# A change to a kernel

A Trainium2 kernel in raw Bass for eight cores. Each change is traced through the code before it is run; then its result is given, and at the end why.

## The inputs

From the reference program:

~~~python
kernel_name = 'mk_seq_preln_d2_jaxref_1024_c0d6e6'
~~~

The reference program's inputs, by name, type and shape, before any split over the cores:

~~~text
L0_attn_x: float32 [16, 2048, 1024]
L0_attn_W_dq: float32 [1024, 256]
L0_attn_W_uq: float32 [256, 1024]
L0_attn_W_dkv: float32 [1024, 256]
L0_attn_W_uk: float32 [256, 1024]
L0_attn_W_uv: float32 [256, 1024]
L0_attn_W_o: float32 [1024, 1024]
L0_ffn_gate_w: float32 [1024, 8]
L0_ffn_gate_b: float32 [8]
L0_ffn_expert_w: float32 [8, 1024, 1024]
L0_ffn_expert_b: float32 [8, 1024]
L1_attn_ln_gamma: float32 [1024]
L1_attn_ln_beta: float32 [1024]
L1_attn_W_qkv: float32 [3072, 1024]
L1_attn_b_qkv: float32 [3072]
L1_attn_W_out: float32 [1024, 1024]
L1_attn_b_out: float32 [1024]
L1_ffn_Wq: float32 [1024, 1024]
L1_ffn_Wk: float32 [1024, 1024]
L1_ffn_Wv: float32 [1024, 1024]
L1_ffn_Wo: float32 [1024, 1024]
L1_ffn_Ws1: float32 [1024, 256]
L1_ffn_bs1: float32 [256]
L1_ffn_Ws2: float32 [256, 1]
L1_ffn_bs2: float32 [1]
~~~

## The kernel

This version passes the check below. Parts that the changes do not touch are left out, as marked.

~~~python
import math
import numpy as np
import concourse.bass as bass
import concourse.mybir as mybir
from concourse.bass_utils import run_bass_kernel_spmd
F32 = mybir.dt.float32
BF16 = mybir.dt.bfloat16
AF = mybir.ActivationFunctionType
ALU = mybir.AluOpType
AX = mybir.AxisListType
S = 2048
DM = 1024
# ... lines 13 to 15 left out
NE = 8
GS = 16
NT = S // 128
EPS = 1e-5
# ... lines 20 to 63 left out
    for hp in range(8):
# ... lines 65 to 95 left out
P0, P1, P2, P3, P4, P5, P6, P_END = (0, 16384, 32768, 40960, 53248, 59392,
                                     63488, 67584)
WOUT_SPLIT = 6
LAG = 1
SUM_LAG = 3
class Ev:
    def __init__(self, sem, n, by=1, off=0):
        self.sem, self.n, self.by, self.off = sem, n, by, off
    def upto(self, seq, i):
        return (seq * self.n + self.off + i + 1) * self.by
class Eng:
# ... lines 107 to 110 left out
        self.order = nc.alloc_semaphore(name + "_order")
        self.n = 0
    def wait_ge(self, ev, seq, i):
        self._at_least(ev.sem, ev.upto(seq, i))
    def after(self, n):
        self._at_least(self.order, n)
# ... lines 117 to 123 left out
    def go(self, ins):
        if self.held is not None:
            ins._wait_ge(*self.held)
            self.held = None
        return ins
    def own(self, ins):
        self.go(ins).then_inc(self.order)
        self.n += 1
        return self.n
    def dma(self, dst, src, ev):
        if self.held is not None:
            self.e.wait_ge(*self.held)
            self.held = None
        self.e.dma_start(dst, src).then_inc(ev.sem, 16)
class Plan:
    def __init__(self, causal, mm_k, mm_v, run):
        self.slots = []
        for hp in range(8):
# ... lines 142 to 153 left out
        for i in full:
            kt = self.slots[i][2]
            if kt % run:
                self.adds[i] = len(self.adds)
            if kt % run == run - 1:
                self.sums_at[i + SUM_LAG].append((self.n_runs, i))
                for j in range(run):
# ... lines 161 to 169 stand in the diff
        def proj(hp):
            k = [(("k", hp, q), j, mm_k, 1.0)
# ... lines 172 to 174 left out
            if hp == 0:
                pair, t0, t1 = 0, 0, 16
            elif hp % 2 == 1:
                pair, t0, t1 = hp // 2 + 1, 0, 8 if hp < 7 else 0
            else:
                pair, t0, t1 = hp // 2, 8, 16
            v = [(("v", pair, t), j, 2 * mm_v, 0.5)
                 for t in range(t0, t1, 2) for j in range(2 * mm_v)]
            nk = [(("nk", hp, 0), j, 4, 0.25) for j in range(4)]
            nq = [(("nq", hp, 0), j, 4, 0.25) for j in range(4)]
            nb = [(("nb", hp, 0), j, 2, 1.0 - 0.75 * j) for j in range(2)]
            h = len(v) // 2
            return k + q[:2 * mm_k] + nk + q[2 * mm_k:] + v[:h] + nq + v[h:] + nb
        def take(units, into, i):
            u = units.pop(0)
            g, j, m, cost = u
# ... lines 191 to 222 stand in the diff
        self.n_groups = len(self.order)
class Core:
    def __init__(self, nc, n_seq):
# ... lines 226 to 233 left out
        self.bn = a("bn", [128, 4 * 12], F32).ap()
        self.mv = a("mv", [128, NT * 2], F32).ap()
        self.lnv = a("lnv", [128, NT * 2], F32).ap()
        self.rs = a("rs", [128, NT * 2], F32).ap()
        self.hs = a("hs", [128, NT * 2], F32).ap()
        self.cst = a("cst", [128, 8], F32).ap()
# ... lines 240 to 253 left out
        self.psb = self.ps.bitcast(BF16)
# ... lines 255 to 267 left out
        self.out_d = nc.dram_tensor("out", [n_seq, S, DM], F32,
                                    kind="ExternalOutput").ap()
        self.plan = (Plan(True, 2, 2, 2), Plan(False, 8, 8, 4))
        self.rows_d = nc.dram_tensor("row_sums", [2, 2, 512], F32).ap()
        self.events()
    def ev(self, name, n, by=1):
        return Ev(self.nc.alloc_semaphore(name), n, by)
    def two(self, name, n0, n1, by=1):
        sem = self.nc.alloc_semaphore(name)
        return Ev(sem, n0 + n1, by), Ev(sem, n0 + n1, by, n0)
    def events(self):
        ev, two = self.ev, self.two
# ... lines 280 to 282 left out
        self.d_blo = d("blo")
# ... lines 284 to 290 stand in the diff
        self.d_w1o = d("w1o")
# ... lines 292 to 297 left out
        p0, p1 = self.plan
        self.t_sc = two("scores", p0.n, p1.n)
        self.t_ex = two("exps", p0.n, p1.n)
        self.t_cx = two("contexts", p0.n, p1.n)
# ... lines 302 to 309 left out
        self.t_cn = two("ctx_scaled", 32, 32)
        self.t_fl = two("fill", p0.n_groups, p1.n_groups)
        self.t_fe = two("fill_out", p0.n_groups, p1.n_groups)
        self.t_sq = two("squares", 64, 64)
        self.t_m8 = two("norm_cols", 16, 16)
        self.t_gv = two("guard_sq", 8, 8)
# ... lines 316 to 322 stand in the diff
        self.c_be = ev("c_be", 1)
        self.c_g, self.c_gf = ev("c_gate", 16), ev("c_gate_read", 4)
        self.c_gl, self.c_ge = ev("c_logit", 4), ev("c_gexp", 4)
        self.c_w = ev("c_w", 4)
        self.c_w16, self.c_wt, self.c_wtv = ev("c_w16", 4), ev("c_wt", 4), ev("c_wtv", 4)
        self.c_x, self.c_xe = ev("c_expert", 256), ev("c_expert_add", 256)
# ... lines 329 to 335 stand in the diff
        self.f_gt, self.f_gtv = ev("f_gt", 2), ev("f_gtv", 2)
        self.f_h, self.f_ss = ev("f_h", 1), ev("f_ss", 1)
# ... lines 338 to 346 left out
    def pl(self, off, w, p0=0, p1=128):
        return self.pool[p0:p1, off:off + w]
    def plf(self, off, w, p0=0, p1=128):
        return self.poolf[p0:p1, off // 2:off // 2 + w]
# ... lines 351 to 354 left out
    def x(self, t, c0=0, w=DM):
        return self.xres[:, t * DM + c0:t * DM + c0 + w]
    @staticmethod
    def kbuf(hp):
        return P3 + (hp % 2) * 2048
# ... lines 360 to 365 stand in the diff
    def acc(self, L, r):
# ... lines 367 to 373 left out
    def sp_row_sums(self, sp, s, L):
        for g in range(32):
# ... lines 376 to 384 left out
            if g:
                sp.wait_ge(self.t_cn[L], s, g - 1)
# ... lines 387 to 423 left out
    def pool_bv(self, po, s, pair):
        p1 = self.plan[1]
        if pair >= 2:
            po.wait_ge(self.t_fe[1], s, p1.groups[("v", pair - 2, 14)])
        else:
            po.wait_ge(self.t_fe[1], s - 1, p1.groups[("v", pair + 2, 14)])
        h = (pair % 2) * 256
        po.dma(self.bvb[:, h:h + 256],
               self.d["b_l1v"][0][pair * 256:pair * 256 + 256]
               .partition_broadcast(128), self.d_bv[pair % 2])
    def pool_program(self, e):
        po = Eng(self.nc, e, "gpsimd")
        po.dma(self.auxb, self.d["aux_b"], self.d_auxb)
        p1 = self.plan[1]
        for s in range(self.n_seq):
            po.wait_ge(self.f_s, s - 1, 31)
# ... lines 440 to 459 stand in the diff
                    po.dma(self.pl(P4 + (hp % 2) * 2048, 2048),
                           self.d["w_l1qk"][hp + 2], self.d_wqk[hp % 2])
                if hp % 2 == 0 and hp < 6:
                    pair = hp // 2
                    po.wait_ge(self.t_fl[1], s, p1.groups[("v", pair, 14)])
                    po.dma(self.pl(P4 + 4096, 2048), self.d["w_l1v"][pair + 1],
                           self.d_wv)
                    self.pool_bv(po, s, pair + 1)
# ... lines 468 to 476 stand in the diff
            po.dma(self.pl(P1 + 14336, 2048), self.d["aux_e"], self.d_exm)
# ... lines 478 to 486 left out
    def transp8(self, pe, bank, src):
        for c in range(8):
            ins = pe.go(pe.e.matmul(self.bankb(bank, 128, c * 128),
                                    src[:, c * 128:c * 128 + 128], self.idb,
                                    start=True, stop=True, is_transpose=True))
        return ins
# ... lines 493 to 525 left out
    def pe_fill(self, pe, s, L, unit, wide=False):
        (kind, n, m), j, end = unit
# ... lines 528 to 530 left out
        if j == 0:
            if f >= 2:
                pe.wait_ge(self.t_fe[L], s, f - 2)
# ... lines 534 to 540 stand in the diff
                w = P1 + (10240 if kind == "k" else 8192)
                src = P1 + (4096 if kind == "k" else 0)
# ... lines 543 to 546 left out
                rhs = self.pl(src + j * 2048 + qb * 512, 512)
# ... lines 548 to 554 stand in the diff
            ins = self.pe_halves(pe, self.bank(b), lhsT, rhs, j == 0, end, wide)
        elif kind == "v":
            pair, t = n, m
            k = 2 if L == 0 else 8
            h, c = j // k, j % k
            if L == 0:
# ... lines 561 to 564 left out
                rhs = self.pl(P1 + 12288 + c * 1024 + pair * 256, 256)
# ... lines 566 to 577 stand in the diff
                start=True, stop=True, tile_position=(0, 32 * j)))
        elif kind == "nb":
# ... lines 580 to 584 left out
        else:
            t, oh = n, m
            if j == 0:
                pe.wait_ge(self.d_w0o if L == 0 else self.d_w1o, s, 0)
                pe.wait_ge(self.t_cn[L], s, (WOUT_SPLIT - 1) * 4 + t // 4)
# ... lines 590 to 595 left out
    def pe_scores(self, pe, s, L, i):
        plan = self.plan[L]
        hp, qb, kt, nkt, r, c0 = plan.slots[i]
# ... lines 599 to 604 left out
        else:
            pe.wait_ge(self.c_xe, s, 255)
        pe.wait_ge(self.t_fe[L], s, plan.groups[("q", hp, 3)])
# ... lines 608 to 623 left out
    def pe_sums(self, pe, s, L, g, src, c0, start, stop):
        if start:
            if g:
                pe.wait_ge(self.t_zc[L], s, g - 1)
# ... lines 628 to 635 stand in the diff
                self.bank(5, w, c0, 64 * h, 64 * h + 64), self.ones[:, 0:64],
# ... lines 637 to 639 left out
    def pe_contexts(self, pe, s, L, i):
        plan = self.plan[L]
        hp, qb, kt, nkt, r, c0 = plan.slots[i]
# ... lines 643 to 657 stand in the diff
                self.bank(4, w, c0, 64 * h, 64 * h + 64),
                self.pl(self.vbuf(pair) + kt * 256 + (hp % 2) * 128 + h * 64, 64),
# ... lines 660 to 664 left out
        ins.then_inc(self.t_cx[L].sem)
    def pe_run_sums(self, pe, s, L, i):
        plan = self.plan[L]
        for r, j in plan.sums_at[i]:
            hp, qb, kt, nkt = plan.slots[j][0:4]
            pe.wait_ge(self.t_ad[L], s, plan.adds[j])
            self.pe_sums(pe, s, L, hp * 4 + qb, self.acc(L, r), 0,
                         kt == plan.run - 1, kt == nkt - 1
                         ).then_inc(self.t_sm[L].sem)
# ... lines 674 to 679 stand in the diff
            for u in plan.pre[i]:
                self.pe_fill(pe, s, L, u)
# ... lines 682 to 689 left out
            if begins:
                self.pe_contexts(pe, s, L, i - LAG)
        for i in range(plan.n + LAG, plan.n + 8):
# ... lines 693 to 700 stand in the diff
        def wo2(t):
            for oh in range(2):
                if t:
                    pe.wait_ge(self.c_woa, s, 2 * (t - 1) + oh)
                else:
                    pe.wait_ge(self.t_ex[0], s, p0.n - 1)
                pe.wait_ge(self.t_cn[0], s, 28 + t // 4)
# ... lines 708 to 713 left out
        def transposes(t):
            if t == 0:
                pe.wait_ge(self.t_fe[0], s, p0.n_groups - 1)
            else:
                pe.wait_ge(self.c_thv, s, t - 1)
            pe.wait_ge(self.c_hi, s, t)
            self.transp8(pe, 6, self.pl(P5 + (t % 2) * 1024, 1024)
                         ).then_inc(self.c_th.sem)
            if t:
                pe.wait_ge(self.c_tlv, s, t - 1)
            pe.wait_ge(self.c_lo, s, t)
            self.transp8(pe, 7, self.pl(P5 + 2048 + (t % 2) * 1024, 1024)
                         ).then_inc(self.c_tl.sem)
        def gate(t):
            b, j = 4 + (t // 4) % 2, t % 4
            if j == 0:
                if t >= 8:
                    pe.wait_ge(self.c_gf, s, t // 4 - 2)
                else:
                    pe.wait_ge(self.t_ce[0], s, 31)
            pe.wait_ge(self.s_gw, 0, 0)
            pe.wait_ge(self.c_tlv, s, t)
            pe.wait_ge(self.c_thv, s, t)
            for c in range(8):
                pe.go(pe.e.matmul(self.bank(b, 16, j * 16),
                                  self.pl(P1 + c * 2048 + t * 128, 128),
                                  self.gw[:, c * 16:c * 16 + 16],
                                  start=c == 0, stop=False))
            for c in range(8):
                ins = pe.go(pe.e.matmul(self.bank(b, 8, j * 16),
                                        self.pl(lot(t) + c * 128, 128),
                                        self.gw[:, c * 16:c * 16 + 8],
                                        start=False, stop=c == 7))
# ... lines 747 to 753 stand in the diff
                        pe.wait_ge(self.c_xe, s, i - 2)
                    else:
                        pe.wait_ge(self.t_ex[0], s, p0.n - 1)
                else:
                    b = i % 4
                    if i < 36:
                        pe.wait_ge(self.c_xe, s, 30 + i % 2)
# ... lines 761 to 772 stand in the diff
            bank = 4 + q % 2
            pe.wait_ge(self.c_gf, s, 2 + q % 2)
            pe.wait_ge(self.c_wtv, s, q - 2) if q >= 2 else None
# ... lines 776 to 782 left out
        def bias(t):
            for nh in range(2):
                if t:
                    pe.wait_ge(self.c_ba, s, 2 * (t - 1) + nh)
# ... lines 787 to 789 left out
                pe.wait_ge(self.c_be, s, 0)
                pe.wait_ge(self.c_wtv, s, t // 4)
                pe.go(pe.e.matmul(self.bank(6 + nh),
                                  self.pl(wt16 + t * 128, 128, 0, 16),
                                  self.pl(be16 + nh * 512, 512, 0, 16),
                                  start=True, stop=True)).then_inc(self.c_b.sem)
        lag = 8
# ... lines 797 to 826 stand in the diff
        gtb, qt, kt, vg = P5, P5 + 1024, P5 + 2048, P5 + 3072
        at, o2, sq = P1, P1 + 4096, P1 + 6144
        ctg, exm = P4 + 4096, P1 + 14336
        p1 = self.plan[1]
        for k in range(NT + 3):
            if k < NT:
                for oh in range(2):
                    if k:
                        pe.wait_ge(self.f_woa, s, 2 * (k - 1) + oh)
                    else:
                        pe.wait_ge(self.t_ex[1], s, p1.n - 1)
                    pe.wait_ge(self.s_brow, 0, 0)
                    pe.wait_ge(self.t_cn[1], s, 28 + k // 4)
# ... lines 840 to 952 left out
    def act_program(self, e):
        ac = Eng(self.nc, e, "scalar")
        ac.wait_ge(self.s_cst, 0, 1)
        for s in range(self.n_seq):
            self.act_pre(ac, s)
            self.act_attention(ac, s, 0)
# ... lines 959 to 964 stand in the diff
        ln = self.lnv.rearrange("p (w t) -> p w t", w=2)[:, which, 2 * g:2 * g + 2]
        rs = self.rs[:, which * NT + 2 * g:which * NT + 2 * g + 2]
        n = ac.own(ac.e.activation(ln.unsqueeze(2), var, AF.Ln,
                                   bias=self.cst[:, which:which + 1],
                                   scale=1.0 if which == 0 else float(1.0 + EPS)))
        ac.after(n)
        ins = ac.go(ac.e.activation(rs, ln, AF.Exp, bias=0.0, scale=-0.5))
        if out is not None:
            ins.then_inc(out.sem)
# ... lines 974 to 1006 left out
        ac.go(ac.e.activation(v, w, AF.Exp, bias=0.0, scale=0.5)
              ).then_inc(self.t_gr[L].sem)
    def act_attention(self, ac, s, L):
        plan = self.plan[L]
        self.act_guard(ac, s, L, 0)
        for i in range(plan.n):
# ... lines 1013 to 1016 left out
            at = self.pl(P5 + (i % 4) * 1024, 1024).rearrange(
                "p (h c) -> p h c", h=2)
            if i >= 4:
                ac.wait_ge(self.t_cx[L], s, i - 4)
# ... lines 1021 to 1025 left out
            ac.go(ac.e.activation(at[:, :, c0:512], src, AF.Exp,
                                  bias=self.negc[:, hp % 2:hp % 2 + 1],
                                  scale=1.0)).then_inc(self.t_ex[L].sem)
            if i in plan.guard_at:
                self.act_guard(ac, s, L, plan.guard_at[i])
    def act_experts(self, ac, s):
# ... lines 1032 to 1038 stand in the diff
                ac.go(ac.e.copy(
# ... lines 1040 to 1057 stand in the diff
                    self.gt[:, 32:64].rearrange("p (t n) -> p t n", n=8),
                    self.gt[:, 0:32].rearrange("p (t n) -> p t n", n=8),
                    AF.Exp, bias=0.0, scale=1.0)).then_inc(self.c_ge.sem)
        for q in range(4):
            ac.wait_ge(self.c_wt, s, q)
            b = 4 + q % 2
# ... lines 1064 to 1071 stand in the diff
                for c in range(8):
# ... lines 1073 to 1079 stand in the diff
                ins.then_inc(self.u_ev.sem)
            if g < 8:
# ... lines 1082 to 1084 left out
    def act_groups(self, ac, s):
        gt = self.gt
        qt, kt, vg = P5 + 1024, P5 + 2048, P5 + 3072
        at, rz, o2, sq = P1, P1 + 2048, P1 + 4096, P1 + 6144
# ... lines 1089 to 1092 left out
        ac.go(ac.e.activation(self.plf(sq, 128), self.bank(5, 128), AF.Exp,
                              bias=gt[:, 2:3], scale=1.0)).then_inc(self.f_pe.sem)
        ac.wait_ge(self.f_g, s, NT - 1)
        for i, (dst0, sc) in enumerate(((qt, 0.125), (kt, 1.0))):
            for hh in range(2):
                ac.wait_ge(self.f_qk, s, 2 * i + hh)
                ac.go(ac.e.activation(self.pl(dst0 + hh * 512, 512),
                                      self.bank(2 * i + hh), AF.Copy, bias=0.0,
                                      scale=sc)).then_inc(self.f_qkv.sem)
# ... lines 1102 to 1126 left out
        dv = Eng(self.nc, e, "vector")
# ... lines 1128 to 1157 left out
    def dve_stats(self, dv, g, out):
        for t in (2 * g, 2 * g + 1):
            b = self.bn[:, (t % 4) * 12:(t % 4) * 12 + 12]
            dv.own(dv.e.bn_stats(b[:, 0:6], self.x(t, 0, 512)))
            n = dv.own(dv.e.bn_stats(b[:, 6:12], self.x(t, 512, 512)))
            dv.after(n)
            ins = dv.go(dv.e.bn_aggr(self.mv[:, 2 * t:2 * t + 2], b))
        ins.then_inc(out.sem)
    def dve_apply(self, dv, t, dst, which, out):
        dv.go(dv.e.tensor_scalar(
            dst, self.x(t), self.mv[:, 2 * t:2 * t + 1],
            self.rs[:, which * NT + t:which * NT + t + 1],
            ALU.subtract, ALU.mult)).then_inc(out.sem)
# ... lines 1171 to 1181 left out
        p1 = self.plan[L]
# ... lines 1183 to 1198 left out
        (kind, n, m), j, end = unit
        plan = self.plan[L]
# ... lines 1201 to 1245 left out
        elif kind in ("nk", "nq"):
# ... lines 1247 to 1275 left out
        plan = self.plan[L]
        if i not in plan.adds:
            return
        hp, qb, kt = plan.slots[i][0:3]
# ... lines 1280 to 1298 left out
        plan = self.plan[L]
# ... lines 1300 to 1309 left out
    def dve_scale(self, dv, s, L, g):
        hp, qb = g // 4, g % 4
        qc = P0 if L == 0 else P1
        dv.wait_ge(self.t_ce[L], s, g)
        dv.wait_ge(self.d_rb[L], s, 2 * g + 1)
        dv.go(dv.e.tensor_tensor(
            self.pl(qc + hp * 2048 + qb * 512, 512), self.cc(L, g), self.wide(L),
            ALU.mult)).then_inc(self.t_cn[L].sem)
    def dve_attention(self, dv, s, L):
        plan = self.plan[L]
# ... lines 1320 to 1322 left out
        ends = {i: s[0] * 4 + s[1] for i, s in enumerate(plan.slots)
# ... lines 1324 to 1336 stand in the diff
                    self.dve_fill(dv, s, L, u)
# ... lines 1338 to 1340 left out
                self.dve_guard(dv, s, L, plan.guard_at[i - 1])
# ... lines 1342 to 1349 stand in the diff
        g = self.gt
        def wo2(t):
            for oh in range(2):
                dv.wait_ge(self.t_fe[0], s, p0.groups[("w", t, oh)])
                dv.wait_ge(self.c_wo, s, 2 * t + oh)
# ... lines 1355 to 1379 stand in the diff
            bh = self.pl(be16, 1024, 0, 16)
# ... lines 1381 to 1388 left out
            dv.go(dv.e.scalar_tensor_tensor(bh, bh, self.mhl[0:16, 0:1], blo,
                                            ALU.mult, ALU.add)
                  ).then_inc(self.c_be.sem)
        def gating(q):
# ... lines 1393 to 1429 left out
            dv.go(dv.e.tensor_tensor(w, l, bc(rw), ALU.mult)).then_inc(self.c_w.sem)
# ... lines 1431 to 1433 left out
            dv.go(dv.e.tensor_copy(w2[:, :, 0], w))
# ... lines 1435 to 1441 stand in the diff
                    dv.wait_ge(self.c_woa, s, 2 * t + nh)
# ... lines 1443 to 1449 stand in the diff
                    xs, self.bank(b), self.w32[:, t * 8 + ex:t * 8 + ex + 1], xs,
                    ALU.mult, ALU.add)).then_inc(self.c_xe.sem)
        def bias(t):
            for nh in range(2):
                dv.wait_ge(self.c_xe, s, 32 + 2 * t + nh)
                dv.wait_ge(self.c_b, s, 2 * t + nh)
                xs = self.x(t, nh * 512, 512)
                dv.go(dv.e.tensor_tensor(xs, xs, self.bank(6 + nh), ALU.add)
                      ).then_inc(self.c_ba.sem)
        lag = 8
# ... lines 1460 to 1466 stand in the diff
                    self.pl(P1, 16384).rearrange("p (c n) -> p c n", c=8)[
# ... lines 1468 to 1493 stand in the diff
            if t >= 4:
                dv.wait_ge(self.u_tr, s, t - 4)
            else:
                dv.wait_ge(self.c_tl, s, 15)
            self.dve_apply(dv, t, self.pl(P5 + (t % 4) * 1024, 1024), 1, self.u_x)
        hs = self.hs[:, 2 * g:2 * g + 2]
        hm = self.hs[:, NT + 2 * g:NT + 2 * g + 2]
        mean = self.mv.rearrange("p (t two) -> p t two", two=2)[
# ... lines 1502 to 1516 stand in the diff
        g32, gt32 = P6, P6 + 2048
        gtb, qt, kt = P5, P5 + 1024, P5 + 2048
        rz, o2, sq = P1 + 2048, P1 + 4096, P1 + 6144
        ctg = P4 + 4096
        for k in range(NT):
            for oh in range(2):
                dv.wait_ge(self.t_fe[1], s, p1.groups[("w", k, oh)])
                dv.wait_ge(self.f_wo, s, 2 * k + oh)
# ... lines 1525 to 1530 stand in the diff
            self.dve_stats(dv, k // 2, self.f_stat)
            dv.wait_ge(self.f_rs, s, k // 2)
            for t in (k - 1, k):
                if t >= 4:
# ... lines 1535 to 1541 stand in the diff
        dv.go(dv.e.tensor_copy(self.plf(g32, 512), self.bank(0)))
        dv.go(dv.e.tensor_copy(self.plf(g32 + 1024, 512), self.bank(1))
# ... lines 1544 to 1663 left out
~~~

## The check

Each version is built for the chip and then run in the instruction-level simulator with its race detector on. The run must end, and the outputs must be finite and agree with the reference within bounds. A version can fail by a data race, a semaphore race, a deadlock, NaN or inf, wrong values, a read of memory that it has not written, or a refusal by the build. The simulator fills memory that was never written with NaN and refuses most reads of bytes that still belong to an earlier tile.

## Change 1, to the kernel above

~~~diff
--- before.py
+++ after.py
@@ -161,9 +161,8 @@
                     self.run_of[i - j] = self.n_runs
                 self.n_runs += 1
         self.groups = {}
+        self.square_no = {}
         self.order = []
-        work = {hp: sum(512 - s[5] for s in self.slots if s[0] == hp)
-                for hp in range(8)}
         self.pre = [[] for _ in range(n + LAG)]
         self.post = [[] for _ in range(n + LAG)]
         self.guard_at = {}
@@ -191,32 +190,59 @@
             if j == 0:
                 self.groups[g] = len(self.order)
                 self.order.append(g)
+                if g[0] in "kq":
+                    self.square_no[g] = len(self.square_no)
             if g[0] == "nb" and j == 1:
                 self.guard_at[min(i + 3, self.last.get((g[1] - 1, 3), 0))] = g[1]
             into.append((g, j, j == m - 1))
             return cost
-        self.init = []
+        def group(kind, m):
+            return [u for u in first if u[0] == (kind, 0, m)]
         first = proj(0)
-        while first:
-            take(first, self.init, -9)
+        self.early, self.init = [], []
+        if causal:
+            order = [("k", q) for q in range(4)] + [("q", q) for q in range(4)]
+            order += [("nk", 0), ("nq", 0), ("v", 0), ("nb", 0), ("v", 2)]
+        else:
+            for q in range(3):
+                units, self_q = group("k", q), []
+                while units:
+                    take(units, self_q, -9)
+                self.early.append(self_q)
+            order = [("q", 0), ("q", 1), ("q", 2), ("v", 0), ("k", 3), ("q", 3),
+                     ("nk", 0), ("nq", 0), ("v", 2), ("nb", 0)]
+        for kind, m in order:
+            units = group(kind, m)
+            while units:
+                take(units, self.init, -9)
         del self.guard_at[-6]
+        for t in range(4, NT, 2):
+            units = group("v", t)
+            half = len(units) // 2
+            while units:
+                take(units, self.post[t - 4 + (len(units) <= half)], 0)
         wout = [(("w", t, oh), j, WOUT_SPLIT, 1.0) for t in range(NT)
                 for oh in range(2) for j in range(WOUT_SPLIT)]
-        at_hp, left = -1, []
+        at_hp, left, at = -1, [], 0
         for i in range(n):
             hp = self.slots[i][0]
             if hp != at_hp:
                 at_hp = hp
                 left = proj(hp + 1) if hp < 7 else wout
                 units = sum(u[3] for u in left) * (1.0 if hp < 7 else 0.75)
-                rate = units / (work[hp] - 6 * 512)
-                credit = 0.0
+                late = 12 if hp == 0 or (hp == 7 and not causal) else 0
+                at = i + late
+                rate = units / (sum(512 - s[5] for s in self.slots[at:]
+                                    if s[0] == hp) - 6 * 512)
             if i + 1 < n and self.slots[i + 1][0] != hp:
                 while left:
                     take(left, self.pre[i], i)
-            credit += rate * (512 - self.slots[i][5])
-            while credit > 0 and left:
-                credit -= take(left, self.post[i], i)
+            if i == at:
+                credit = 0.0
+            if i >= at:
+                credit += rate * (512 - self.slots[i][5])
+                while credit > 0 and left:
+                    credit -= take(left, self.post[i], i)
         self.flush = []
         while left:
             take(left, self.flush, n)
@@ -284,7 +310,7 @@
         self.d_x = [d(f"x{b}") for b in range(8)]
         self.d_out = [d(f"out{b}") for b in range(8)]
         self.d_w0a, self.d_w0b, self.d_w0o = d("w0a"), d("w0b"), d("w0o")
-        self.d_exp = (d("exp_even", 4), d("exp_odd", 4))
+        self.d_exp = [d(f"exp_{b}", 2) for b in range(4)]
         self.d_be = d("be", 2)
         self.d_wqk = (d("wqk_even", 4), d("wqk_odd", 4))
         self.d_wv, self.d_bv = d("wv", 4), (d("bv_even", 2), d("bv_odd", 2))
@@ -316,7 +342,7 @@
         self.t_gr = two("guard_root", 8, 8)
         self.t_ng = two("guard", 8, 8)
         self.c_wo, self.c_woa = ev("c_wo", 32), ev("c_woa", 32)
-        self.c_stat, self.c_rs = ev("c_stat", 8), ev("c_rs", 8)
+        self.c_stat = ev("c_stat", 16)
         self.c_x32, self.c_hi, self.c_lo = ev("c_x32", 16), ev("c_hi", 16), ev("c_lo", 16)
         self.c_th, self.c_thv = ev("c_th", 16), ev("c_thv", 16)
         self.c_tl, self.c_tlv = ev("c_tl", 16), ev("c_tlv", 16)
@@ -329,7 +355,7 @@
         self.c_b, self.c_ba = ev("c_bias", 32), ev("c_bias_add", 32)
         self.u_stat, self.u_rs = ev("u_stat", 8), ev("u_rs", 8)
         self.u_x, self.u_tr, self.u_ev = ev("u_x", 16), ev("u_tr", 16), ev("u_ev", 8)
-        self.u_res = ev("u_res", 16)
+        self.u_hs, self.u_res = ev("u_hs", 8), ev("u_res", 16)
         self.f_wo, self.f_woa = ev("f_wo", 32), ev("f_woa", 32)
         self.f_stat, self.f_rs = ev("f_stat", 8), ev("f_rs", 8)
         self.f_x, self.f_g, self.f_g32 = ev("f_x", 16), ev("f_groups", 16), ev("f_g32", 1)
@@ -360,6 +386,14 @@
     @staticmethod
     def vbuf(pair):
         return P3 + 4096 + (pair % 2) * 4096
+    EXPERT_AT = (P3, P2, P0, P0 + 8192, P0, P0 + 8192, P3 + 4096, P2)
+    EXPERT_BUF = (0, 1, 2, 3, 2, 3, 0, 1)
+    EXPERT_USE = (0, 0, 0, 0, 1, 1, 1, 1)
+    @staticmethod
+    def nth(ex, t, nh):
+        if ex < 6:
+            return ex * 32 + 2 * t + nh
+        return 192 + 4 * t + 2 * (ex - 6) + nh
     @staticmethod
     def temp(L):
         return P4 if L == 0 else P2
@@ -440,20 +474,24 @@
             po.dma(self.pl(P4, 4096), self.d["w_l0a"], self.d_w0a)
             po.dma(self.pl(P1 + 8192, 6144), self.d["w_l0b"], self.d_w0b)
             po.dma(self.pl(P2, 8192), self.d["w_l0o"], self.d_w0o)
-            for ex in range(NE):
+            for ex in (0, 1, 2, 3, 6, 7, 4, 5):
                 if ex == 0:
-                    po.wait_ge(self.t_cx[0], s, self.plan[0].n - 1)
-                elif ex == 1:
+                    po.wait_ge(self.t_cn[0], s, 31)
+                elif ex < 4:
                     po.wait_ge(self.c_wo, s, 31)
                 else:
-                    po.wait_ge(self.c_x, s, 32 * (ex - 1) - 1)
-                po.dma(self.pl(P3 if ex % 2 == 0 else P2, 8192),
-                       self.d["w_exp"][ex], self.d_exp[ex % 2])
-            po.wait_ge(self.c_x, s, 255)
-            po.dma(self.pl(P4, 2048), self.d["w_l1qk"][0], self.d_wqk[0])
-            po.dma(self.pl(P4 + 4096, 2048), self.d["w_l1v"][0], self.d_wv)
-            po.dma(self.pl(P4 + 2048, 2048), self.d["w_l1qk"][1], self.d_wqk[1])
-            self.pool_bv(po, s, 0)
+                    po.wait_ge(self.c_be, s, 0)
+                    po.wait_ge(self.c_x, s, self.nth(ex - 6 if ex > 5 else ex - 2,
+                                                     15, 1))
+                po.dma(self.pl(self.EXPERT_AT[ex], 8192), self.d["w_exp"][ex],
+                       self.d_exp[self.EXPERT_BUF[ex]])
+                if ex == 7:
+                    po.wait_ge(self.c_b, s, 31)
+                    po.dma(self.pl(P4, 2048), self.d["w_l1qk"][0], self.d_wqk[0])
+                    po.dma(self.pl(P4 + 4096, 2048), self.d["w_l1v"][0], self.d_wv)
+                    po.dma(self.pl(P4 + 2048, 2048), self.d["w_l1qk"][1],
+                           self.d_wqk[1])
+                    self.pool_bv(po, s, 0)
             for hp in range(8):
                 if hp < 6:
                     po.wait_ge(self.t_fl[1], s, p1.groups[("q", hp, 3)])
@@ -468,9 +506,8 @@
             po.wait_ge(self.t_fl[1], s, p1.groups[("nb", 7, 0)])
             po.dma(self.pl(P0, 8192), self.d["w_l1o"], self.d_w1o)
             po.dma(self.pl(P0 + 8192, 8192), self.d["w_fq"], self.d_fq)
-            po.wait_ge(self.t_cx[1], s, p1.n - 1)
+            po.wait_ge(self.t_cn[1], s, 31)
             po.dma(self.pl(P3, 8192), self.d["w_fv"], self.d_fv)
-            po.wait_ge(self.t_cn[1], s, 31)
             po.dma(self.pl(P2, 8192), self.d["w_fk"], self.d_fk)
             po.wait_ge(self.f_wo, s, 31)
             po.dma(self.pl(P0, 8192), self.d["w_fo"], self.d_fo)
@@ -534,7 +571,7 @@
             elif L == 0:
                 pe.wait_ge(self.a_tev, s, 15)
             else:
-                pe.wait_ge(self.u_ev, s, 7)
+                pe.wait_ge(self.c_ba, s, 31)
         if kind in "kq":
             hp, qb = n, m
             if L == 0:
@@ -548,7 +585,7 @@
             else:
                 if j == 0:
                     pe.wait_ge(self.d_wqk[hp % 2], s, hp // 2)
-                    pe.wait_ge(self.u_ev, s, 7)
+                    pe.wait_ge(self.u_ev, s, 2 * qb + 1)
                 lhsT = self.pl(P4 + (hp % 2) * 2048
                                + (1024 if kind == "k" else 0) + j * 128, 128)
                 rhs = self.pl(P0 + j * 2048 + qb * 512, 512)
@@ -566,12 +603,13 @@
             else:
                 if j == 0:
                     pe.wait_ge(self.d_wv, s, pair)
+                    pe.wait_ge(self.u_ev, s, t // 2)
                 lhsT = self.pl(P0 + c * 2048 + (t + h) * 128, 128)
                 rhs = self.pl(P4 + 4096 + c * 256, 256)
             ins = self.pe_halves(pe, self.bank(b, 256, 256 * h), lhsT, rhs,
                                  c == 0, c == k - 1, wide)
         elif kind in ("nk", "nq"):
-            pe.wait_ge(self.t_sq[L], s, 8 * n + 4 * (kind == "nq") + j)
+            pe.wait_ge(self.t_sq[L], s, self.plan[L].square_no[(kind[1], n, j)])
             ins = pe.go(pe.e.matmul(
                 self.bank(b, p0=32 * j, p1=32 * j + 32), self.ones[:, 0:32],
                 self.pl(P6 + 2048 * (kind == "nq") + j * 512, 512),
@@ -628,8 +666,7 @@
             elif L == 0:
                 pe.wait_ge(self.f_add, s - 1, 31)
             else:
-                pe.wait_ge(self.c_gf, s, 3)
-                pe.wait_ge(self.c_wtv, s, 3)
+                pe.wait_ge(self.u_ev, s, 7)
         w = 512 - c0
         for h in range(2):
             ins = pe.go(pe.e.matmul(
@@ -643,15 +680,14 @@
         at = P5 + (i % 4) * 1024
         w = 512 - c0
         pair, g = hp // 2, hp * 4 + qb
-        pe.wait_ge(self.t_fe[L], s, plan.groups[("v", pair, 14)])
+        pe.wait_ge(self.t_fe[L], s, plan.groups[("v", pair, kt - kt % 2)])
         if kt == 0:
             if g:
                 pe.wait_ge(self.t_ce[L], s, g - 1)
             elif L == 0:
                 pe.wait_ge(self.f_add, s - 1, 31)
             else:
-                pe.wait_ge(self.c_gf, s, 3)
-                pe.wait_ge(self.c_wtv, s, 3)
+                pe.wait_ge(self.u_ev, s, 7)
         pe.wait_ge(self.t_ex[L], s, i)
         for h in range(2):
             ins = pe.go(pe.e.matmul(
@@ -674,6 +710,8 @@
     def pe_attention(self, pe, s, L):
         plan = self.plan[L]
         for u in plan.init:
+            if L == 1 and u[0:2] == (("k", 0, 3), 0):
+                self.pe_l1_transposes(pe, s, 7)
             self.pe_fill(pe, s, L, u, True)
         self.pe_scores(pe, s, L, 0)
         for i in range(plan.n + LAG):
@@ -693,8 +731,18 @@
             self.pe_run_sums(pe, s, L, i)
         for u in plan.flush:
             self.pe_fill(pe, s, L, u, True)
+    def pe_l1_transposes(self, pe, s, h):
+        for j in range(2):
+            t = 2 * h + j
+            if h:
+                pe.wait_ge(self.u_ev, s, h - 1)
+            else:
+                pe.wait_ge(self.c_gf, s, 3)
+                pe.wait_ge(self.c_wtv, s, 3)
+            pe.wait_ge(self.u_x, s, t)
+            self.transp8(pe, 4 + j, self.pl(P5 + (t % 4) * 1024, 1024)
+                         ).then_inc(self.u_tr.sem)
     def pe_experts(self, pe, s):
-        ew = lambda ex: P3 if ex % 2 == 0 else P2
         lot = lambda t: P4 + (t % 2) * 1024
         be16, wt16 = P4 + 2048, P4 + 3072
         p0 = self.plan[0]
@@ -747,7 +795,7 @@
             ins.then_inc(self.c_g.sem)
         def expert(ex, t):
             for nh in range(2):
-                i = ex * 32 + t * 2 + nh
+                i = self.nth(ex, t, nh)
                 if ex == 0:
                     b = i % 2
                     if i >= 2:
@@ -761,12 +809,12 @@
                         pe.wait_ge(self.c_woa, s, 31)
                     else:
                         pe.wait_ge(self.c_xe, s, i - 4)
-                pe.wait_ge(self.d_exp[ex % 2], s, ex // 2)
+                pe.wait_ge(self.d_exp[self.EXPERT_BUF[ex]], s, self.EXPERT_USE[ex])
                 pe.wait_ge(self.c_thv, s, t)
                 for c in range(8):
                     ins = pe.go(pe.e.matmul(
                         self.bank(b), self.pl(P1 + c * 2048 + t * 128, 128),
-                        self.pl(ew(ex) + c * 1024 + nh * 512, 512),
+                        self.pl(self.EXPERT_AT[ex] + c * 1024 + nh * 512, 512),
                         start=c == 0, stop=c == 7))
                 ins.then_inc(self.c_x.sem)
         def weights_t(q):
@@ -797,30 +845,27 @@
         for k in range(NT + lag):
             if k < NT:
                 wo2(k)
-            if 0 <= k - 2 < NT:
-                transposes(k - 2)
             if 0 <= k - 3 < NT:
-                gate(k - 3)
+                transposes(k - 3)
+            if 0 <= k - 4 < NT:
+                gate(k - 4)
             if k >= lag:
                 expert(0, k - lag)
         for q in range(4):
             weights_t(q)
-        for ex in range(1, NE - 1):
+        for ex in range(1, 6):
             for t in range(NT):
                 expert(ex, t)
                 if ex == 1:
                     bias(t)
-        for k in range(NT + 6):
-            if k < NT:
-                expert(NE - 1, k)
-            h = (k - 1) // 2 - 2
-            if k % 2 == 1 and 0 <= h < 8:
-                for j in range(2):
-                    t = 2 * h + j
-                    pe.wait_ge(self.u_ev, s, h - 1) if h else pe.wait_ge(self.c_ba, s, 31)
-                    pe.wait_ge(self.u_x, s, t)
-                    self.transp8(pe, 6 + j, self.pl(P5 + (t % 4) * 1024, 1024)
-                                 ).then_inc(self.u_tr.sem)
+        for t in range(NT):
+            expert(6, t)
+            expert(7, t)
+            if t % 2 == 1 and t > 1:
+                self.pe_l1_transposes(pe, s, (t - 1) // 2 - 1)
+            if t in (6, 10, 14):
+                for u in self.plan[1].early[(t - 6) // 4]:
+                    self.pe_fill(pe, s, 1, u, True)
     def pe_groups(self, pe, s):
         fq, fk, fv, fo = P0 + 8192, P2, P3, P0
         g32, gt32 = P6, P6 + 2048
@@ -959,6 +1004,28 @@
             self.act_experts(ac, s)
             self.act_attention(ac, s, 1)
             self.act_groups(ac, s)
+    def act_tile_norm(self, ac, s, t):
+        ln, rs = self.lnv[:, t:t + 1], self.rs[:, t:t + 1]
+        x32 = self.plf(P6 + (t % 2) * 2048, 1024)
+        ac.wait_ge(self.c_stat, s, t)
+        n = ac.own(ac.e.activation(ln, self.mv[:, 2 * t + 1:2 * t + 2], AF.Ln,
+                                   bias=self.cst[:, 0:1], scale=1.0))
+        ac.after(n)
+        n = ac.own(ac.e.activation(rs, ln, AF.Exp, bias=0.0, scale=-0.5))
+        ac.after(n)
+        n = ac.own(ac.e.activation(self.hs[:, NT + t:NT + t + 1],
+                                   self.hs[:, t:t + 1], AF.Identity, bias=0.0,
+                                   scale=rs))
+        ac.after(n)
+        ac.wait_ge(self.c_lo, s, t - 2) if t >= 2 else ac.wait_ge(
+            self.t_cx[0], s, self.plan[0].n - 1)
+        ac.go(ac.e.activation(x32, self.x(t), AF.Identity,
+                              bias=self.hs[:, NT + t:NT + t + 1], scale=rs)
+              ).then_inc(self.c_x32.sem)
+        ac.wait_ge(self.c_th, s, t - 2) if t >= 2 else None
+        ac.wait_ge(self.c_x32, s, t)
+        ac.go(ac.e.copy(self.pl(P5 + (t % 2) * 1024, 1024), x32)
+              ).then_inc(self.c_hi.sem)
     def act_rstd(self, ac, g, which, out):
         var = self.mv.rearrange("p (t two) -> p t two", two=2)[
             :, 2 * g:2 * g + 2, 1:2]
@@ -1032,7 +1099,9 @@
         lot = lambda t: P4 + (t % 2) * 1024
         wt16 = P4 + 3072
         for k in range(NT + 8):
-            t = k - 2
+            if 1 <= k <= NT:
+                self.act_tile_norm(ac, s, k - 1)
+            t = k - 3
             if 0 <= t < NT:
                 ac.wait_ge(self.c_g, s, t - 2) if t >= 2 else None
                 ac.wait_ge(self.c_tl, s, t)
@@ -1040,18 +1109,7 @@
                     self.pl(lot(t), 1024).rearrange("p (c n) -> p c n", c=8),
                     self.bankb(7).rearrange("p (c n) -> p c n", c=8))
                     ).then_inc(self.c_tlv.sem)
-            if k < NT and k % 2 == 1:
-                g = k // 2
-                ac.wait_ge(self.c_stat, s, g)
-                self.act_rstd(ac, g, 0, self.c_rs)
-                for t in (2 * g, 2 * g + 1):
-                    ac.wait_ge(self.c_th, s, t - 2) if t >= 2 else ac.wait_ge(
-                        self.t_cx[0], s, self.plan[0].n - 1)
-                    ac.wait_ge(self.c_x32, s, t)
-                    ac.go(ac.e.copy(self.pl(P5 + (t % 2) * 1024, 1024),
-                                    self.plf(P6 + (t % 2) * 2048, 1024))
-                          ).then_inc(self.c_hi.sem)
-            kg = k - 3
+            kg = k - 4
             if 0 <= kg < NT and kg % 4 == 3:
                 ac.wait_ge(self.c_gl, s, kg // 4)
                 ac.go(ac.e.activation(
@@ -1064,8 +1122,8 @@
             ac.go(ac.e.copy(self.pl(wt16 + q * 512, 512, 0, 16),
                             self.psb[0:16, b * 1024:b * 1024 + 512])
                   ).then_inc(self.c_wtv.sem)
-        for g in range(8 + 3):
-            h = g - 2
+        for g in range(8 + 1):
+            h = g - 1
             if 0 <= h < 8:
                 ac.wait_ge(self.d_vl1, 0, 0)
                 ac.wait_ge(self.u_tr, s, 2 * h + 1)
@@ -1073,7 +1131,7 @@
                     ins = ac.go(ac.e.activation(
                         self.pl(P0 + c * 2048 + h * 256, 256).rearrange(
                             "p (j n) -> p j n", j=2),
-                        self.psb[:, 6 * 1024:8 * 1024].rearrange(
+                        self.psb[:, 4 * 1024:6 * 1024].rearrange(
                             "p (j n) -> p j n", j=2)[:, :, c * 128:c * 128 + 128],
                         AF.Identity, bias=self.vl1[:, 8 + c:9 + c],
                         scale=self.vl1[:, c:c + 1]))
@@ -1324,13 +1382,18 @@
                 if plan.last[s[0:2]] == i}
         rows_lag = LAG if L == 0 else SUM_LAG
         for i in range(plan.n + 16):
+            if i == plan.n + LAG:
+                for u in plan.flush:
+                    self.dve_fill(dv, s, L, u)
+            if L == 1 and i % 24 == 20 and i // 24 < NT:
+                self.dve_residual(dv, s, i // 24)
             if i - LAG in ends:
                 self.dve_copy_sums(dv, s, L, ends[i - LAG], i - LAG)
             if i - rows_lag in ends:
                 self.dve_copy_rows(dv, s, L, ends[i - rows_lag], i - rows_lag)
             if i - rows_lag - 3 in ends:
                 self.dve_reciprocal(dv, s, L, ends[i - rows_lag - 3])
-            if i - rows_lag - 9 in ends:
+            if i - rows_lag - 9 in ends and ends[i - rows_lag - 9] < 31:
                 self.dve_scale(dv, s, L, ends[i - rows_lag - 9])
             if i < plan.n + LAG:
                 for u in plan.pre[i]:
@@ -1342,8 +1405,6 @@
             if i < plan.n + LAG:
                 for u in plan.post[i]:
                     self.dve_fill(dv, s, L, u)
-        for u in plan.flush:
-            self.dve_fill(dv, s, L, u)
     def dve_experts(self, dv, s):
         p0 = self.plan[0]
         be16 = P4 + 2048
@@ -1355,25 +1416,25 @@
                 xs = self.x(t, oh * 512, 512)
                 dv.go(dv.e.tensor_tensor(xs, xs, self.bank(2 + oh), ALU.add)
                       ).then_inc(self.c_woa.sem)
-        def norm(k):
-            dv.wait_ge(self.c_woa, s, 4 * k + 3)
-            self.dve_stats(dv, k, self.c_stat)
-            dv.wait_ge(self.c_rs, s, k)
-            for t in (2 * k, 2 * k + 1):
-                x32 = self.plf(P6 + (t % 2) * 2048, 1024)
-                if t >= 2:
-                    dv.wait_ge(self.c_hi, s, t - 2)
-                    dv.wait_ge(self.c_lo, s, t - 2)
-                else:
-                    dv.wait_ge(self.t_cn[0], s, 31)
-                self.dve_apply(dv, t, x32, 0, self.c_x32)
-                dv.wait_ge(self.c_tl, s, t - 2) if t >= 2 else None
-                dv.wait_ge(self.c_x32, s, t)
-                dv.wait_ge(self.c_hi, s, t)
-                dv.go(dv.e.tensor_tensor(
-                    self.pl(P5 + 2048 + (t % 2) * 1024, 1024), x32,
-                    self.pl(P5 + (t % 2) * 1024, 1024), ALU.subtract)
-                    ).then_inc(self.c_lo.sem)
+        def stats(t):
+            b = self.bn[:, (t % 4) * 12:(t % 4) * 12 + 12]
+            dv.wait_ge(self.c_woa, s, 2 * t + 1)
+            dv.own(dv.e.bn_stats(b[:, 0:6], self.x(t, 0, 512)))
+            n = dv.own(dv.e.bn_stats(b[:, 6:12], self.x(t, 512, 512)))
+            dv.after(n)
+            n = dv.own(dv.e.bn_aggr(self.mv[:, 2 * t:2 * t + 2], b))
+            dv.after(n)
+            dv.go(dv.e.tensor_scalar(self.hs[:, t:t + 1],
+                                     self.mv[:, 2 * t:2 * t + 1], -1.0, None,
+                                     ALU.mult)).then_inc(self.c_stat.sem)
+        def low(t):
+            dv.wait_ge(self.c_tl, s, t - 2) if t >= 2 else None
+            dv.wait_ge(self.c_hi, s, t)
+            dv.go(dv.e.tensor_tensor(
+                self.pl(P5 + 2048 + (t % 2) * 1024, 1024),
+                self.plf(P6 + (t % 2) * 2048, 1024),
+                self.pl(P5 + (t % 2) * 1024, 1024), ALU.subtract)
+                ).then_inc(self.c_lo.sem)
         def bias_rows():
             braw = self.plf(P3 + 8192, 1024, 0, 16)
             blo = self.plf(P3 + 10240, 1024, 0, 16)
@@ -1435,7 +1496,7 @@
             dv.go(dv.e.tensor_copy(w2[:, :, 1], w)).then_inc(self.c_w16.sem)
         def expert(ex, t):
             for nh in range(2):
-                i = ex * 32 + t * 2 + nh
+                i = self.nth(ex, t, nh)
                 b = i % 2 if ex == 0 else i % 4
                 if ex == 0:
                     dv.wait_ge(self.c_w, s, t // 4)
@@ -1443,7 +1504,7 @@
                 elif ex == 2:
                     dv.wait_ge(self.c_ba, s, 2 * t + nh)
                 else:
-                    dv.wait_ge(self.c_xe, s, i - 32)
+                    dv.wait_ge(self.c_xe, s, self.nth(ex - 1, t, nh))
                 dv.wait_ge(self.c_x, s, i)
                 xs = self.x(t, nh * 512, 512)
                 dv.go(dv.e.scalar_tensor_tensor(
@@ -1460,7 +1521,12 @@
         for k in range(NT + lag):
             if k < NT:
                 wo2(k)
-            t = k - 2
+                stats(k)
+            if k == 2:
+                self.dve_scale(dv, s, 0, 31)
+            if 0 <= k - 2 < NT:
+                low(k - 2)
+            t = k - 3
             if 0 <= t < NT:
                 dv.wait_ge(self.c_th, s, t)
                 dv.go(dv.e.tensor_copy(
@@ -1468,26 +1534,27 @@
                         :, :, t * 128:t * 128 + 128],
                     self.bankb(6).rearrange("p (c n) -> p c n", c=8))
                     ).then_inc(self.c_thv.sem)
-            if k < NT and k % 2 == 1:
-                norm(k // 2)
-            if k == 2:
+            if k == 3:
                 bias_rows()
-            if k >= 3 and k - 3 < NT and (k - 3) % 4 == 3:
-                gating((k - 3) // 4)
+            if k >= 4 and k - 4 < NT and (k - 4) % 4 == 3:
+                gating((k - 4) // 4)
             if k >= lag:
                 expert(0, k - lag)
-        for ex in range(1, NE - 1):
+        for ex in range(1, 6):
             for t in range(NT):
                 expert(ex, t)
                 if ex == 1:
                     bias(t)
-        for k in range(NT + 6):
-            if k < NT:
-                expert(NE - 1, k)
-            if k % 2 == 1 and k < NT:
-                self.dve_l1_norm(dv, s, (k - 1) // 2)
+        for t in range(NT):
+            expert(6, t)
+            if t in (7, 11, 15):
+                for u in self.plan[1].early[(t - 7) // 4]:
+                    self.dve_fill(dv, s, 1, u)
+            expert(7, t)
+            if t % 2 == 1:
+                self.dve_l1_norm(dv, s, (t - 1) // 2)
     def dve_l1_norm(self, dv, s, g):
-        dv.wait_ge(self.c_xe, s, 224 + 4 * g + 3)
+        dv.wait_ge(self.c_xe, s, self.nth(7, 2 * g + 1, 1))
         self.dve_stats(dv, g, self.u_stat)
         dv.wait_ge(self.u_rs, s, g)
         for t in (2 * g, 2 * g + 1):
@@ -1502,15 +1569,15 @@
             :, 2 * g:2 * g + 2, 0:1]
         rs = self.rs[:, 2 * g:2 * g + 2]
         dv.own(dv.e.tensor_scalar(hs, rs, 1.0, None, ALU.add))
-        n = dv.own(dv.e.tensor_tensor(hm.unsqueeze(2), mean, rs.unsqueeze(2),
-                                      ALU.mult))
-        dv.after(n)
-        for t in (2 * g, 2 * g + 1):
-            dv.wait_ge(self.u_x, s, t)
-            dv.go(dv.e.tensor_scalar(
-                self.x(t), self.x(t), self.hs[:, t:t + 1],
-                self.hs[:, NT + t:NT + t + 1], ALU.mult, ALU.subtract)
-                ).then_inc(self.u_res.sem)
+        dv.go(dv.e.tensor_tensor(hm.unsqueeze(2), mean, rs.unsqueeze(2),
+                                 ALU.mult)).then_inc(self.u_hs.sem)
+    def dve_residual(self, dv, s, t):
+        dv.wait_ge(self.u_hs, s, t // 2)
+        dv.wait_ge(self.u_x, s, t)
+        dv.go(dv.e.tensor_scalar(
+            self.x(t), self.x(t), self.hs[:, t:t + 1],
+            self.hs[:, NT + t:NT + t + 1], ALU.mult, ALU.subtract)
+            ).then_inc(self.u_res.sem)
     def dve_groups(self, dv, s):
         gt = self.gt
         p1 = self.plan[1]
@@ -1525,6 +1592,8 @@
                 xs = self.x(k, oh * 512, 512)
                 dv.go(dv.e.tensor_tensor(xs, xs, self.bank(2 + oh), ALU.add)
                       ).then_inc(self.f_woa.sem)
+            if k == 2:
+                self.dve_scale(dv, s, 1, 31)
             if k % 2 == 0:
                 continue
             dv.wait_ge(self.f_woa, s, 2 * k + 1)
@@ -1535,7 +1604,6 @@
                     dv.wait_ge(self.f_g, s, t - 4)
                 else:
                     dv.wait_ge(self.t_cx[1], s, p1.n - 1)
-                    dv.wait_ge(self.t_cn[1], s, 31)
                 self.dve_apply(dv, t, self.plf(P5 + (t % 4) * 2048, 1024), 0,
                                self.f_x)
         dv.wait_ge(self.f_g, s, NT - 1)
~~~

### Trace

1. Hunks in diff order, no judgement.
 - `Plan`: `square_no`; hp 0 is split into `early`, `init` and `post[0..11]`; the `late = 12` start.
 - Events: `d_exp` becomes four semaphores, `c_stat` 16, `c_rs` removed, `u_hs` added.
 - `EXPERT_AT/BUF/USE` and `nth`; Pool load order 0,1,2,3,6,7,4,5; later `t_cn[.] 31` gates.
 - PE: fill waits, `square_no`, context v wait, banks 4/5 for layer-1 transposes, gate and transpose lags, experts 6 and 7 interleaved.
 - ACT: `act_tile_norm` (P6, P5, hs, rs, lnv); evacuation from banks 4/5.
 - DVE: flush moved, scale 31 delayed, `stats`/`low`, residual spread over attention.

2. Plan groups. In `g[0] in "kq"`, "nk" and "nq" are not substrings, so only k and q count. Layer 1 hp 0 numbers k0,k1,k2,q0,q1,q2,k3,q3 as 0..7; `nk` j=3 waits 6. Later pairs take k0..k3 then q0..q3, giving the old 8n+4+j. The `nb` of hp 0 is taken with i=-9, so the key is min(-6, 0) = -6 and `del` finds it.
 v groups t=4..14: layer 1 has 16 units, half 8; `len(units) <= half` is evaluated before the pop, so 8 go to `post[t-4]` and 8 to `post[t-3]`. t=14 ends in `post[11]`. Can hp 1 units interleave? `at = 0 + 12`, so they start in `post[12]`. Group numbers equal execution order.

3. Context v wait: `groups[("v", pair, kt - kt % 2)]`. Layer 1 context kt=14 is issued at iteration 15; v 14 is filled at 10 and 11. In layer 0, slots 4..11 are qb 1, kt 0..7; kt=6 is slot 10, and v 6 ends in `post[3]`. No context precedes its fill.

4. Expert buffers. ex 0 at P3 (8192) waits `t_cn[0]` 31. ex 1 at P2 and 2, 3 in P0 wait `c_wo` 31, after the last wo2 reads of P2 and P0. ex 6 covers P3+4096..P3+12288, where `braw` sits at P3+8192 and `blo` at P3+10240; does it overwrite them? `po.wait_ge(self.c_be, s, 0)` closes it, with c_x 31 for ex 0. ex 7 at P2 waits c_x 63; ex 4 waits 95, ex 5 waits 127. Uses per buffer: 0 then 6, 1 then 7, 2 then 4, 3 then 5, matching `EXPERT_USE`. `w_l1qk` enters P4 after `c_b` 31, the last read of be16 and wt16; the gate reads of lot precede it on PE.

5. `nth`: ex 5 ends at 191; (6,t) gives 192+4t, +1 and (7,t) gives +2, +3; t=15 ends at 255. PE and DVE issue in that order, so `i - 4` and `i % 4` stay sequential. The add of ex 7 waits nth(6,t), the previous update of the same x half.

6. Delayed scale 31. It runs at DVE k=2, while PE wo2 needs `28 + t // 4`, first 31 at t=12. Pool and PE wait forward only. Its operands `cc` and `wide` have their definitions left out; `temp(0)` is P4. lot(0) at P4 is written by ACT after c_tl(0), which follows c_lo(0), issued on DVE after scale 31; bias_rows follows on DVE at k=3. The Trainium skill's PSUM page gives VectorE a strict FIFO queue; also, `dve_stats` signals two tiles with its last instruction.
 Could x32(0) in P6 strike a late scale operand? ACT starts it after c_stat(0), so before scale 31 possibly. P6 holds the squares, read before the last contexts, and the printed temp is P4. Nothing printed puts cc or wide in P6.

7. The new normalisation loop, by k. ACT norm(k-1) needs c_stat(k-1) (DVE k-1), c_lo(k-3) (DVE k-1) and c_th(k-3) (PE k). PE transposes(k-3) needs c_hi(k-3) (ACT k-2), c_lo(k-3) (DVE k-1), c_thv(k-4) and c_tlv(k-4) (k-1). DVE low(k-2) needs c_hi(k-2) (ACT k-1) and c_tl(k-4) (PE k-1); its c_thv copy needs c_th(k-3) (PE k). ACT lot(k-3) needs c_tl(k-3) (PE k) and c_g(k-5) (PE k-1). At k=3 ACT norm(2) comes before lot(0), and PE transposes(0) needs nothing from lot(0). Gating(0) is at DVE k=7, gate(3) at PE k=7, exp at ACT k=7; the last is k=19 of 24. No cycle.
 Buffers: x32 reuse waits c_lo(t-2); hi reuse waits c_th(t-2), and DVE's read of hi is covered by the same c_lo. DVE's later in-place add to x(t) follows c_thv, hence ACT's read of x(t).
 The ACT chain ln → rs → hs → x32 has `ac.after(n)` between each, and copy waits c_x32. Identity with AP scale and bias is already used in the layer-1 evacuation.

8. Layer-1 transposes. PE h = (t-1)//2 - 1: t=3 gives 0, t=15 gives 6; h=7 comes in init before k3. ACT at g evacuates g-1 and then makes rstd(g). DVE norm(h+1) at t=2h+3 waits that rstd, which waits transposes(h), issued after expert(7, 2h+3). PE needs only c_xe i-4, and DVE finishes those adds before the norm. No cycle.
 Banks 4/5: h=0 waits c_gf 3 and c_wtv 3; h>0 waits u_ev h-1; ACT reads both after u_tr 2h+1; attention waits u_ev 7.
 ACT writes all of P0: are experts 4 and 5 still read? PE finished both before experts 6 and 7, and matmuls complete in program order.

9. Early fills. k0 after t=6 waits u_ev 1 (transposes through h=1 at t=5); k1 at t=10 waits 3 (h=3 at t=9); k2 at t=14 waits 5 (h=5 at t=13). f=0,1 wait c_ba 31; f=2 waits t_fe 0, met by DVE at t=7. DVE writes kbuf(0) at P3..P3+2048 and the squares in P6; ex 6 starts at P3+4096, and the last P6 reads, by low, are covered by DVE's c_tl 15 wait in `dve_l1_norm` at t=1, since PE's transposes(15) waits c_lo 15. Init q2 waits u_ev 5, issued; k3 waits 7, its transposes just before.

10. Moved flush. PE issues it after run sums through n+7. Those need t_ad and t_zc 30; group 30 ends at n-17, so its rows are copied before n+1. The add calls are left out, though they belong to slots below n. Flush w units need t_cn 23. No cycle shows. The row copy of 31 follows and waits on sums already issued.

11. Residual: i = 20, 44, ..., 380 covers t=0..15, before w fills start at slot 460. `u_hs` on the second small op covers the first in FIFO order.
 In groups, apply(0,1) at k=1 writes P5..P5+4096, the at tiles, after t_cx; P6 tiles come at k=3, after scale 31 at k=2. P2 and P3 loads wait t_cn[1] 31.

12. The riskiest new access is ACT's x32(0) write into P6 without the old t_cn 31 wait; it is closed by t_cx n-1 plus c_stat(0), with temp at P4. What remains is in the omitted lines (`acc`, `wide`, the square writes of `dve_fill`). No printed line yields a fault, so the forecast is a pass.

Verdict before the run: it passes the check (chance of passing: 80 in 100).

### Result

The version passed the check. It also gave the right result on a Trainium2 chip.

## Why change 1 passed

A near version failed with a data race:

~~~text
RaceCondition: Single-core race (core 0)
READ(pool) without proper synchronization with prior op WRITE(pool) which is DVE instruction #1123, but this READ is only synchronized with DVE instructions through #1122.
Prior Instruction I-31064 : DVE TensorTensor wait:S[fill_out]>=160 out=[dt.bfloat16@pool_set+65024:[[67584, 128], [1, 512]]] in=[dt.bfloat16@pool_set+42496:[[67584, 128], [1, 512]], dt.bfloat16@pool_set+42496:[[67584, 128], [1, 512]]] op=AluOpType.mult  update:S[squares]++1
[cut]
~~~

From that version to this one:

~~~diff
--- before.py
+++ after.py
@@ -162,4 +162,5 @@
                 self.n_runs += 1
         self.groups = {}
+        self.square_no = {}
         self.order = []
         self.pre = [[] for _ in range(n + LAG)]
@@ -190,4 +191,6 @@
                 self.groups[g] = len(self.order)
                 self.order.append(g)
+                if g[0] in "kq":
+                    self.square_no[g] = len(self.square_no)
             if g[0] == "nb" and j == 1:
                 self.guard_at[min(i + 3, self.last.get((g[1] - 1, 3), 0))] = g[1]
@@ -607,5 +610,5 @@
                                  c == 0, c == k - 1, wide)
         elif kind in ("nk", "nq"):
-            pe.wait_ge(self.t_sq[L], s, 8 * n + 4 * (kind == "nq") + j)
+            pe.wait_ge(self.t_sq[L], s, self.plan[L].square_no[(kind[1], n, j)])
             ins = pe.go(pe.e.matmul(
                 self.bank(b, p0=32 * j, p1=32 * j + 32), self.ones[:, 0:32],
@@ -1602,5 +1605,4 @@
                 else:
                     dv.wait_ge(self.t_cx[1], s, p1.n - 1)
-                    dv.wait_ge(self.t_cn[1], s, 31)
                 self.dve_apply(dv, t, self.plf(P5 + (t % 4) * 2048, 1024), 0,
                                self.f_x)
~~~

The easiest place to break was the square count awaited by the norm fill of the first head pair in layer 1. There the groups now run k0, k1, k2, q0, q1, q2, v0, k3, q3, so the k3 square is number 6 of `squares`. The old `8 * n + 4 * (kind == "nq") + j` gives 3 for `nk`, j = 3, which is the q0 square. `self.plan[L].square_no[(kind[1], n, j)]` gives 6 and keeps the read behind its write.

The near version's message fits this pair. Its output offset 65024 is P6 + 1536, the fourth 512 block. Its input 42496 is P3 + 1536, the fourth block of `kbuf(0)`. Layer 0 has 152 fill groups (88 k, q and norm groups, 32 v, 32 w), so `fill_out` >= 160 is group 7 of layer 1, which is k3. The message does not name the reader; likely it is the `nk` matmul with j = 3.

It was ordered only through #1122, likely the k3 copy, since `nk` is group 9 and `pe.wait_ge(self.t_fe[L], s, f - 2)` gives group 7. The deciding rule, a read ordered after the write of its bytes, comes from the message; the numbering comes from the code.

The trace in hindsight. The forecast was right. Step 2 decided it: the order 0 to 7 and "`nk` j=3 waits 6" are correct, and this is what the near version lacked. The last step instead called the x32 write into P6 the riskiest access. Step 2's "giving the old 8n+4+j" holds for the q squares; the k squares give 8n+j. Step 8's "PE needs only c_xe i-4" is false: its transposes also wait on `u_x` and `u_ev`, and the early fills on `u_ev`; the order shown there still has no cycle. Step 10's "The row copy of 31 follows" holds only for layer 1: layer 0 has `rows_lag = LAG`, so its copy runs at i = n, before the flush at n + `LAG`; PE issues the sums before its own flush, so no cycle arises there either. Steps 6, 10 and 12 rested on left-out lines; the pass settles in the simulator that `cc`, `wide` and `acc` gave no race.

To carry over. When a change reorders the producers of a counted semaphore, recompute every consumer's count from the new issue order; a formula such as `8 * n + j` is valid only for the order it was written for.
